# A change to a kernel

A Trainium2 kernel in Tile for eight cores. Each change is traced through the code before it is run; then its result is given, and at the end why.

## The inputs

From the reference program:

~~~python
kernel_name = 'mk_xattn_seq_d2_seqx_r8_f164f6'
~~~

The reference program's inputs, by name, type and shape, before any split over the cores:

~~~text
x: bfloat16 [8, 256, 160]
ctx_768: bfloat16 [8, 512, 96]
L0_xattn_n1_g: bfloat16 [160]
L0_xattn_n1_b: bfloat16 [160]
L0_xattn_q1: bfloat16 [160, 160]
L0_xattn_k1: bfloat16 [160, 160]
L0_xattn_v1: bfloat16 [160, 160]
L0_xattn_o1_w: bfloat16 [160, 160]
L0_xattn_o1_b: bfloat16 [160]
L0_xattn_n2_g: bfloat16 [160]
L0_xattn_n2_b: bfloat16 [160]
L0_xattn_q2: bfloat16 [160, 160]
L0_xattn_k2: bfloat16 [96, 160]
L0_xattn_v2: bfloat16 [96, 160]
L0_xattn_o2_w: bfloat16 [160, 160]
L0_xattn_o2_b: bfloat16 [160]
L0_xattn_n3_g: bfloat16 [160]
L0_xattn_n3_b: bfloat16 [160]
L0_xattn_ff_w1: bfloat16 [160, 1280]
L0_xattn_ff_b1: bfloat16 [1280]
L0_xattn_ff_w2: bfloat16 [640, 160]
L0_xattn_ff_b2: bfloat16 [160]
L1_xattn_Wq: bfloat16 [160, 160]
L1_xattn_Wk: bfloat16 [96, 160]
L1_xattn_Wv: bfloat16 [96, 160]
L1_xattn_Wq_ca: bfloat16 [4, 160]
L1_xattn_Wk_ca: bfloat16 [96, 160]
L1_xattn_Wv_ca: bfloat16 [96, 160]
L1_xattn_Wout: bfloat16 [160, 160]
L1_xattn_b_out: bfloat16 [160]
~~~

## The kernel

This version passes the check below. Parts that the changes do not touch are left out, as marked.

~~~python
from concourse import mybir
import concourse.bass as bass
BF = mybir.dt.bfloat16
F32 = mybir.dt.float32
I32 = mybir.dt.int32
ACTF = mybir.ActivationFunctionType
ALU = mybir.AluOpType
AX = mybir.AxisListType
ET = mybir.EngineType
def input_shard_spec():
    b = ("core_a", "core_b", "hbm")
    return {"x": (b, None, None), "ctx_768": (b, None, None)}
def kernel(tc, ins, outs):
    nc = tc.nc
    out = outs[0]
    L0 = lambda n: ins["L0_xattn_" + n]
    L1 = lambda n: ins["L1_xattn_" + n]
    S8 = 8.0 ** -0.5
    S20 = 20.0 ** -0.5
    G = nc.gpsimd
    V = nc.vector
    A = nc.scalar
    with (
        tc.tile_pool(name="sb", bufs=1) as sb,
        tc.tile_pool(name="pp", bufs=4) as pp,
        tc.psum_pool(name="ps", bufs=1) as psp,
    ):
        def T(name, shape, dt=BF):
            return sb.tile(shape, dt, name=name)
        cnt = [0, 0]
        def PB(bank, shape, dt=F32):
            cnt[0] += 1
            return psp.tile(shape, dt, name="b%d_%d" % (bank, cnt[0]), offset=2048 * bank)
        def MS(shape, dt=F32):
            return PB(7, shape, dt)
        def AV(shape=(128, 512), dt=F32):
            return PB(6, list(shape), dt)
        def SC():
            cnt[1] ^= 1
            return PB(3 - 3 * cnt[1], [128, 3, 512])
        def mm(o, l, r, start=True, stop=True, **kw):
            nc.tensor.matmul(o, l, r, start=start, stop=stop, **kw)
        with tc.manual_schedule(engines={ET.PE, ET.DVE, ET.Activation, ET.Pool}):
            def wload(name, src, bias=None):
                t = T(name, [81 if bias is not None else 80, 2, src.shape[1]])
                SP.dma_start(out=t[0:80], in_=src.rearrange("(k p) n -> p k n", p=80))
                if bias is not None:
                    SP.dma_start(out=t[80:81, 1, :], in_=bias.rearrange("(o n) -> o n", o=1))
                return t
            def gbload(n):
                t = T(n + "gb_b", [80, 2, 2])
                with nc.allow_non_contiguous_dma(reason="tiny"):
                    SP.dma_start(out=t[:, 0, :], in_=L0(n + "_g").rearrange("(k p) -> p k", p=80))
                    SP.dma_start(out=t[:, 1, :], in_=L0(n + "_b").rearrange("(k p) -> p k", p=80))
                return t, T(n + "gb", [80, 2, 2], F32)
            def load(name, src):
                t = T(name, list(src.shape))
                SP.dma_start(out=t[:], in_=src[:, :])
                return t
            SP = nc.sync
# ... lines 61 to 107 left out
            def ln_stats(xin, n):
                st = T("st" + n, [128, 6], F32)
                mv = T("mv" + n, [128, 2], F32)
                rs = T("rs" + n, [128, 1], F32)
                V.bn_stats(st[:], xin)
                V.bn_aggr(mv[:], st[:])
                V.tensor_scalar(rs[:], mv[:, 1:2], 1e-5, None, ALU.add)
                G.tensor_tensor(rs[:], rs[:], nhalf[:], ALU.pow)
                return mv, rs
            def ln_norm(xin, n, mv, rs):
                xn = T("xn" + n, [128, 160])
                V.tensor_scalar(xn[:], xin, mv[:, 0:1], rs[:, 0:1], ALU.subtract, ALU.mult)
                return xn
            def transp80(src, pt, ident_n=128):
                for k in range(2):
                    nc.tensor.transpose(pt[:, k, :], src[:, 80 * k:80 * k + 80], ident[:ident_n, :ident_n])
            def ln_hT(xn, gb, hT, cols, banks):
                if len(banks) == 1:
                    pt = PB(banks[0], [80, 2, 128], BF)
# ... lines 127 to 137 left out
            def rep(w, name):
                r = T(name, [80, 2, 4, 32])
                G.tensor_copy(r[:], w[0:80, :, None, 128:160].to_broadcast([80, 2, 4, 32]))
                reps[id(w)] = r
            def wblk(w, k, blk):
                if blk == 0:
                    return w[0:80, k, 0:128]
                return reps[id(w)][:, k].rearrange("p a b -> p (a b)")
            def projT(ps, w, blk, hT, cols):
                for k in range(2):
                    mm(ps, wblk(w, k, blk), hT[0:80, k, cols], start=(k == 0), stop=(k == 1))
            def qmask(ps, dst):
                V.tensor_tensor(dst, ps[:, None, :].to_broadcast([128, 4, 128]),
                                mask[:, :, None].to_broadcast([128, 4, 128]), ALU.mult)
# ... lines 152 to 185 left out
            qmask(pq1[:], qm1[0][:, 1])
            cnt[1] = 1
            def front():
                ps = MS([128, 256])
                projT(ps[:], k1, 1, h1T, slice(0, 256))
                V.tensor_copy(kT1[:, 1, :], ps[:])
                ps = AV([128, 320])
                for jt in range(2):
                    for k in range(2):
                        mm(ps[:, 160 * jt:160 * jt + 160], h1T[:, k, 128 * jt:128 * jt + 128], v1[0:80, k, :], start=(k == 0), stop=(k == 1))
                V.tensor_copy(va1[:, :, :, 0:8], ps[:].rearrange("p (t h d) -> p t h d", t=2, d=8))
            def rest1():
                for blk in range(2):
                    ps = MS([128, 128])
                    projT(ps[:], q1, blk, h1T, h1)
                    qmask(ps[:], qm1[1][:, blk])
                    yield 1
                ps = MS([128, 512])
                mm(ps[:], k2r[:].rearrange("p a b -> p (a b)"), ctxT[:])
                V.tensor_copy(kT2[:, 1, :], ps[:])
                yield 1
                for c in range(2):
                    ps = MS([128, 320])
                    for t in range(2):
                        mm(ps[:, 160 * t:160 * t + 160], ctxT[:, 128 * (2 * c + t):128 * (2 * c + t) + 128], v2[:])
                    V.tensor_copy(va2[:, 2 * c:2 * c + 2, :, 0:8], ps[:].rearrange("p (t h d) -> p t h d", t=2, d=8))
                    if c == 0:
                        yield 1
            class Att:
                def __init__(self, units, smat, avmat, scale, fin):
                    self.units, self.smat, self.avmat, self.scale, self.fin = units, smat, avmat, scale, fin
                    self.av, self.first = None, True
            tasks = []
            def spawn(gen, at=None):
                try:
                    t = [gen, next(gen), at is not None]
                    tasks.insert(len(tasks) if at is None else at, t)
                    return t
                except StopIteration:
                    pass
            def step(t):
                try:
                    t[1] = next(t[0])
                except StopIteration:
                    tasks.remove(t)
            def pull():
                free, ran = True, False
                for i, t in enumerate(list(tasks)):
                    if t[1] > 0:
                        t[1] -= 1
                        if i == 0 and t[1] < 2:
                            free = False
                    elif free and not ran:
                        step(t)
                        ran = True
            def lazy(gen):
                yield 0
                yield from gen
            def finish(t):
                while t in tasks:
                    step(t)
            def finish_all():
                while tasks:
                    step(tasks[0])
            def groups_of(a):
                gs = [a.units[i:i + 3] for i in range(0, len(a.units), 3)]
                return [Group(a, us, i == len(gs) - 1) for i, us in enumerate(gs)]
            class Group:
                def __init__(self, a, us, last):
                    self.a, self.us, self.last = a, us, last
                def scores(self):
                    self.sc = SC()
                    for s, u in enumerate(self.us):
                        self.a.smat(u, self.sc[:, s, :])
                def consume(self):
                    self.p = pp.tile([128, 3, 512], BF, name="p")
                    m = len(self.us)
                    A.activation(self.p[:, 0:m, :], self.sc[:, 0:m, :], ACTF.Exp, scale=self.a.scale)
                def post(self):
                    a = self.a
                    if a.av is None:
                        a.av = AV([128, 512], F32)
                    for s, u in enumerate(self.us):
                        a.avmat(u, self.p[:, s, :], a)
                    if self.last:
                        spawn(a.fin(a.av), sum(t[2] for t in tasks))
            def stream(items, pre=None, hooks={}):
                n = len(items)
                for it in items[0:2]:
                    it.scores()
                if pre:
                    pre()
                for g, it in enumerate(items):
                    it.consume()
                    last = getattr(it, "last", False)
                    if last:
                        it.post()
                    if g + 2 < n:
                        items[g + 2].scores()
                    if not last and not (g + 1 < n and getattr(items[g + 1], "last", False)):
                        pull()
                    if not last:
                        it.post()
                    if g < n - 1 and not (getattr(items[g + 1], "last", False)):
                        pull()
                    if g in hooks:
                        hooks[g]()
            def attn8(qm, kT, va, njt, fin):
                units = []
                for kk in range(njt):
                    units += [(rg, kk, rg, 0) for rg in range(4)]
                units += [(4, jt, jt % 4, 1) for jt in range(njt)]
                def smat(u, o):
                    g, jt, rg, blk = u
                    r = slice(32 * rg, 32 * rg + 32)
                    mm(o, kT[r, blk, 128 * jt:128 * jt + 128], qm[r, blk, :, :].rearrange("p a b -> p (a b)"))
                def avmat(u, p, a):
                    g, jt, rg, blk = u
                    for lh in range(4):
                        h = 4 * g + lh
                        mm(a.av[:, 9 * h:9 * h + 9], p[:, 128 * lh:128 * lh + 128], va[:, jt, h, :],
                           start=a.first, stop=True, skip_group_check=True)
                        a.first = False
                return Att(units, smat, avmat, S8, fin)
            def norm(av, H, d, n, P=128):
                a3 = av[:P, 0:H * (d + 1)].rearrange("p (h e) -> p h e", e=d + 1)
                rl = T("rl" + n, [P, H], F32)
                V.reciprocal(rl[:], a3[:, :, d])
                o = T("on" + n, [P, H, d])
                V.tensor_tensor(o[:], a3[:, :, 0:d], rl[:, :, None].to_broadcast([P, H, d]), ALU.mult)
                return o[:].rearrange("p h e -> p (h e)")
# ... lines 317 to 319 left out
            def gap20(w, name, rows):
                g = T(name, [rows, 8, 32])
                G.memset(g[:], 0.0)
                G.tensor_copy(g[:, :, 0:20], w[:].rearrange("p (h d) -> p h d", d=20))
                return g[:].rearrange("p h e -> p (h e)")
# ... lines 325 to 331 left out
            E = T("E", [96, 2, 128])
# ... lines 333 to 346 left out
            G.memset(xg[:], 0.0)
            G.memset(xg[:, :, :, 20:21], 1.0)
            qcn = T("qcn", [96, 8, 32])
            qcT = T("qcT", [128, 2, 96])
            wqT = T("wqT", [80, 2, 160])
            kb = T("kb", [80, 2, 8, 4])
            vb = T("vb", [80, 2, 8, 4])
            Mt = T("Mt", [80, 2, 32])
            Nt = T("Nt", [32, 160])
            wqcag = gap20(wqca, "wqcag", 4)
            caT = ctxT[:].rearrange("p (t j) -> p t j", j=128)[:, :, 127]
            oTs = {}
            for n in ("10", "11", "20", "21", "30", "31"):
                oTs[n] = T("oT" + n, [81, 2, 128])
                G.memset(oTs[n][64:81, 1, :], 1.0)
            def otrans(o, n):
                pt = MS([80, 2, 128], BF)
                transp80(o, pt)
                V.tensor_copy(oTs[n][0:80], pt[:])
                return oTs[n]
            def oproj(oT, w, res, xo):
                ps = MS([128, 160])
                mm(ps[:], oT[0:80, 0, :], w[0:80, 0, :], True, False)
                mm(ps[:], oT[0:81, 1, :], w[0:81, 1, :], False, True)
                V.tensor_tensor(xo, ps[:], res, ALU.add)
            def chain(av, n, w, res, xo, gb, gbb, hT, banks, lazily=False):
                if lazily:
                    yield 0
                o = norm(av, 20, 8, n)
                yield 1
                oT = otrans(o, n)
                yield 0
                oproj(oT, w, res, xo)
                mv, rs = ln_stats(xo, n + "n")
                if gbb is not None:
                    V.tensor_copy(gb[:], gbb[:])
                yield 3
                xn = ln_norm(xo, n + "n", mv, rs)
                ln_hT(xn, gb, hT, slice(0, 128), banks)
                yield 0
            x1 = [T("x1%d" % h, [128, 160], F32) for h in range(2)]
            x2 = [T("x2%d" % h, [128, 160], F32) for h in range(2)]
            x3 = [T("x3%d" % h, [128, 160], F32) for h in range(2)]
            h2T = [T("h2T%d" % h, [80, 2, 128]) for h in range(2)]
            qm2 = [T("qm2%d" % h, [128, 2, 4, 128]) for h in range(2)]
# ... lines 392 to 395 left out
            def chain1(hf):
                def f(av):
                    yield from chain(av, "1%d" % hf, o1, x[:, hf, :], x1[hf][:], gb2, gb2b if hf == 0 else None, h2T[hf], ((7, 2), (7,))[hf], hf == 1)
                    for blk in range(2):
                        ps = MS([128, 128])
                        projT(ps[:], q2, blk, h2T[hf], slice(0, 128))
                        qmask(ps[:], qm2[hf][:, blk])
                        if blk == 0:
                            chain1_ready.append(hf)
                            yield 1
                return f
            def chain2(hf):
                def f(av):
                    yield from chain(av, "2%d" % hf, o2, x1[hf][:], x2[hf][:], gb3, gb3b if hf == 0 else None, h3T[hf], ((7,), (7, 5))[hf])
                return f
            spawn_rest = lambda: (front(), spawn(lazy(rest1())))
            stream([g for hf in range(2) for g in groups_of(attn8(qm1[hf], kT1, va1, 2, chain1(hf)))], pre=spawn_rest)
            cA, cB = [t for t in tasks if t[2]]
            for t in [t for t in tasks if not t[2]]:
                finish(t)
            pks = [PB(b, [128, 512]) for b in (0, 1)]
            pvs = [PB(b, [128, 320]) for b in (3, 4)]
            pw = PB(5, [128, 320])
            for blk in range(2):
                mm(pks[blk][:], wkg[:, 128 * blk:128 * blk + 128], ctxT[:])
            for t in range(4):
                mm(pvs[t // 2][:, 160 * (t % 2):160 * (t % 2) + 160], ctxT[:, 128 * t:128 * t + 128], wv[:])
            for blk in range(2):
                A.copy(kT3[:, blk, :], pks[blk][:])
            A.copy(va3[:, 0:2, :, 0:20], pvs[0][:].rearrange("p (t h d) -> p t h d", t=2, d=20))
            step(cA)
            A.copy(va3[:, 2:4, :, 0:20], pvs[1][:].rearrange("p (t h d) -> p t h d", t=2, d=20))
            for blk in range(2):
                mm(pw[:, 160 * blk:160 * blk + 160], sel[:].rearrange("p a b -> p (a b)"), wq[:, blk, :])
            A.copy(wqg[:, :, :, 0:20], pw[:].rearrange("p (b h d) -> p b h d", b=2, d=20))
            step(cA)
            step(cB)
            cnt[1] = 0
            def prepare():
                ps = MS([96, 256])
                mm(ps[:], ca[:], wqcag)
                V.tensor_scalar(qcn[:].rearrange("p h e -> p (h e)"), ps[:], S20, None, ALU.mult)
                yield 1
                pt = MS([80, 2, 160], BF)
                for a in range(2):
                    for b in range(2):
                        nc.tensor.transpose(pt[:, a, 80 * b:80 * b + 80], wq[:, b, 80 * a:80 * a + 80], ident[:80, :80])
                V.tensor_copy(wqT[:], pt[:])
                yield 1
                pt = MS([128, 2, 96], BF)
                for blk in range(2):
                    nc.tensor.transpose(pt[:, blk, :], qcn[:, 4 * blk:4 * blk + 4, :].rearrange("p h e -> p (h e)"), ident[:96, :96])
                V.tensor_copy(qcT[:], pt[:])
                yield 1
                ps = MS([80, 2, 2, 4])
                for i, w in enumerate((wkca, wvca)):
                    for k in range(2):
                        mm(ps[:, i, k, :], w[:, 80 * k:80 * k + 80], caT)
                for i, dst in enumerate((kb, vb)):
                    V.tensor_tensor(dst[:], ps[:, i, :, None, :].to_broadcast([80, 2, 8, 4]),
                                    hmask[:, :, :, None].to_broadcast([80, 2, 8, 4]), ALU.mult)
                yield 1
                ps = MS([80, 512])
                for b in range(2):
                    for a in range(2):
                        mm(ps[:, 32 * b:32 * b + 32], wqT[:, a, 80 * b:80 * b + 80], kb[:, a, :, :].rearrange("p h t -> p (h t)"), start=(a == 0), stop=(a == 1))
                for a in range(2):
                    mm(ps[0:32, 64:224], vb[:, a, :, :].rearrange("p h t -> p (h t)"), wo[0:80, a, :], start=(a == 0), stop=(a == 1))
                V.tensor_scalar(Mt[:].rearrange("p a n -> p (a n)"), ps[:, 0:64], S20, None, ALU.mult)
                V.tensor_copy(Nt[:], ps[0:32, 64:224])
            class FF1:
                def __init__(self, hf, bank):
                    self.hf, self.g, self.a = hf, PB(bank, [128, 2, 512]), PB(bank + 2, [128, 512])
                    self.ge, self.ff = T("ge%d" % hf, [128, 640]), T("ff%d" % hf, [128, 640])
                def mms(self, lo, hi):
                    gf = self.g[:].rearrange("p a b -> p (a b)")
                    for i in range(lo, hi):
                        f = (5, 6, 7, 8, 9, 4, 0, 1, 2, 3)[i]
                        d = gf[:, 128 * i:128 * i + 128] if i < 6 else self.a[:, 128 * (i - 6):128 * (i - 6) + 128]
                        h = h3T[self.hf]
                        mm(d, w1[0:80, 0, 128 * f:128 * f + 128], h[0:80, 0, :], True, False)
                        mm(d, w1[0:81, 1, 128 * f:128 * f + 128], h[0:81, 1, :], False, True)
                def gelu(self):
                    A.activation(self.ge[:], self.g[:].rearrange("p a b -> p (a b)")[:, 0:640], ACTF.Gelu)
                def mult(self):
                    V.tensor_tensor(self.ff[:, 0:512], self.a[:], self.ge[:, 0:512], ALU.mult)
                    V.tensor_tensor(self.ff[:, 512:640], self.g[:, 1, 128:256], self.ge[:, 512:640], ALU.mult)
            xgT = T("xgT", [128, 2, 256])
            qT3 = T("qT3", [128, 2, 256])
            mnx = [T("mnx%d" % h, [96, 2, 4], F32) for h in range(2)]
            def ff2(hf, ff):
                ps = AV([128, 160], F32)
                mm(ps[:], h3T[hf][0:81, 1, :], b2z[:], True, False)
                for f in range(5):
                    mm(ps[:], ff[:, 128 * f:128 * f + 128], w2[:, f, :], start=False, stop=(f == 4))
                V.tensor_tensor(xg[:, hf, :, 0:20], ps[:].rearrange("p (h d) -> p h d", d=20),
                                x2[hf][:].rearrange("p (h d) -> p h d", d=20), ALU.add)
                return ps
            def xfinal(hf, ps):
                V.tensor_tensor(x3[hf][:], ps[:], x2[hf][:], ALU.add)
            def xtrans(hf, bank=7):
                cols = slice(128 * hf, 128 * hf + 128)
                pt = PB(bank, [128, 2, 128], BF)
                for blk in range(2):
                    nc.tensor.transpose(pt[:, blk, :], xg[:, hf, 4 * blk:4 * blk + 4, :].rearrange("p h e -> p (h e)"), ident[:])
                (A.copy if hf == 0 else V.tensor_copy)(xgT[:, :, cols], pt[:])
            def qproj3(hf):
                cols = slice(128 * hf, 128 * hf + 128)
                ps = MS([128, 2, 128])
                for cb in range(2):
                    for rb in range(2):
                        mm(ps[:, cb, :], wqg[:, rb, 4 * cb:4 * cb + 4, :].rearrange("p h e -> p (h e)"), xgT[:, rb, cols],
                           start=(rb == 0), stop=(rb == 1))
                V.tensor_copy(qT3[:, :, cols], ps[:])
            class CaMax:
                def __init__(self, hf, banks, before=None, after=None):
                    self.hf, self.banks, self.before, self.after = hf, banks, before, after
                def scores(self):
                    if self.before:
                        self.before()
                    cols = slice(128 * self.hf, 128 * self.hf + 128)
                    sc = PB(self.banks[0], [128, 3, 512])
                    ps = PB(self.banks[1], [96, 256])
                    for blk in range(2):
                        for lh in range(4):
                            r = slice(32 * lh, 32 * lh + 32)
                            d = sc[0:96, lh, 128 * blk:128 * blk + 128] if lh < 3 else ps[:, 128 * blk:128 * blk + 128]
                            mm(d, qcT[r, blk, :], xgT[r, blk, cols])
                    m = mnx[self.hf]
                    V.tensor_reduce(m[:, :, 0:3].rearrange("p b l -> p l b"), sc[0:96, :, 0:256].rearrange("p l (b j) -> p l b j", b=2),
                                    AX.X, ALU.max, negate=True)
                    V.tensor_reduce(m[:, :, 3], ps[:].rearrange("p (b j) -> p b j", b=2), AX.X, ALU.max, negate=True)
                    if self.after:
                        self.after()
                def consume(self):
                    cnt[1] ^= 1
                def post(self):
                    pass
            fA = []
            def early_ff():
                fA.append(FF1(0, 3 - 3 * (1 - cnt[1])))
                fA[0].mms(0, 2)
            spawn(lazy(prepare()))
            stream([g for hf in range(2) for g in groups_of(attn8(qm2[hf], kT2, va2, 4, chain2(hf)))], hooks={12: early_ff})
            for t in [t for t in tasks if not t[2]]:
                finish(t)
            cB = tasks[0]
            fA = fA[0]
            lo = 3 - 3 * (1 - cnt[1])
            fA.mms(2, 6)
            fA.gelu()
            step(cB)
            fA.mms(6, 10)
            step(cB)
            fA.mult()
            step(cB)
            ps = ff2(0, fA.ff)
            xfinal(0, ps)
            finish(cB)
            xtrans(0, lo)
            fB = FF1(1, 3 - lo)
            fB.mms(0, 3)
            CaMax(0, (lo, 6)).scores()
            qproj3(0)
            fB.mms(3, 6)
            fB.gelu()
            fB.mms(6, 10)
            fB.mult()
            ps = ff2(1, fB.ff)
            cnt[1] = (0 if lo == 0 else 1)
            p2T = T("p2T", [32, 256])
            qcm = T("qcm", [128, 2, 96])
            def ca_query():
                V.tensor_tensor(qcn[:, :, 20:21], mnx[0][:].rearrange("p b l -> p (b l)")[:, :, None],
                                mnx[1][:].rearrange("p b l -> p (b l)")[:, :, None], ALU.min)
                pt = MS([128, 2, 96], BF)
                for blk in range(2):
                    nc.tensor.transpose(pt[:, blk, :], qcn[:, 4 * blk:4 * blk + 4, :].rearrange("p h e -> p (h e)"), ident[:96, :96])
                V.tensor_copy(qcm[:], pt[:])
            ca_av = []
            class CaGroup:
                def __init__(self, hs, first):
                    self.hs, self.first = hs, first
                def scores(self):
                    self.sc = SC()
                    for blk in range(2):
                        for jt in range(2):
                            for s, lh in enumerate(self.hs):
                                r = slice(32 * lh, 32 * lh + 32)
                                c = 96 * (2 * blk + jt)
                                mm(self.sc[:, s, c:c + 96], xgT[r, blk, 128 * jt:128 * jt + 128], qcm[r, blk, :])
                def consume(self):
                    m = len(self.hs)
                    self.p = pp.tile([128, 3, 512], BF, name="p")
                    A.activation(self.p[:, 0:m, 0:384], self.sc[:, 0:m, 0:384], ACTF.Exp)
                def post(self):
                    first = self.first
                    if first:
                        ca_av.append(MS([96, 512]))
                    av = ca_av[0]
                    for s, lh in enumerate(self.hs):
                        for blk in range(2):
                            h = 4 * blk + lh
                            for jt in range(2):
                                c = 96 * (2 * blk + jt)
                                mm(av[0:96, 21 * h:21 * h + 21], self.p[:, s, c:c + 96], xg[:, jt, h, 0:21],
                                   start=first, stop=True, skip_group_check=True)
                                first = False
                    if not self.first:
                        ca_av.append(spawn(ca_tail(), 0))
            def ca_tail():
                c1 = norm(ca_av[0], 8, 20, "ca", 96)
                yield 0
                pt = MS([80, 2, 96], BF)
                transp80(c1, pt, 96)
                c1T = T("c1T", [80, 2, 96])
                V.tensor_copy(c1T[:], pt[:])
                yield 0
                p2s = MS([96, 8, 4])
                for k in range(2):
                    mm(p2s[:].rearrange("p h t -> p (h t)"), c1T[:, k, :], Mt[:, k, :], start=(k == 0), stop=(k == 1))
                mx = T("mx", [96, 8], F32)
                V.tensor_reduce(mx[:], p2s[:], AX.X, ALU.max)
                sd = T("sd", [96, 8, 4], F32)
                V.tensor_tensor(sd[:], p2s[:], mx[:, :, None].to_broadcast([96, 8, 4]), ALU.subtract)
                pe = T("pe", [96, 8, 4], F32)
                A.activation(pe[:], sd[:], ACTF.Exp)
                sm = T("sm", [96, 8], F32)
                V.tensor_reduce(sm[:], pe[:], AX.X, ALU.add)
                rsm = T("rsm", [96, 8], F32)
                V.reciprocal(rsm[:], sm[:])
                p2 = T("p2", [96, 8, 4])
                V.tensor_tensor(p2[:], pe[:], rsm[:, :, None].to_broadcast([96, 8, 4]), ALU.mult)
                yield 1
                pq = MS([32, 256])
                mm(pq[:], p2[:].rearrange("p h t -> p (h t)"), E[:].rearrange("p h j -> p (h j)"))
                V.tensor_copy(p2T[:], pq[:])
            mine = T("mine", [128, 2, 160])
            def attn20(hf, fin):
                cols = slice(128 * hf, 128 * hf + 128)
                def smat(h, o):
                    r = slice(32 * (h % 4), 32 * (h % 4) + 32)
                    for jt in range(4):
                        mm(o[:, 128 * jt:128 * jt + 128], kT3[r, h // 4, 128 * jt:128 * jt + 128], qT3[r, h // 4, cols])
                def avmat(h, p, a):
                    for jt in range(4):
                        mm(a.av[:, 21 * h:21 * h + 21], p[0:127, 128 * jt:128 * jt + 128], va3[0:127, jt, h, :],
                           start=a.first, stop=True, skip_group_check=True)
                        a.first = False
                return Att(list(range(8)), smat, avmat, S20, fin)
            def fin3(hf):
                def f(av):
                    o = norm(av, 8, 20, "3%d" % hf)
                    yield 0
                    oT = otrans(o, "3%d" % hf)
                    if hf == 0:
                        yield 0
                        oproj(oT, wo, x3[0][:], x3[0][:])
                return f
            gA, gB = [groups_of(attn20(hf, fin3(hf))) for hf in range(2)]
            smax = CaMax(1, (3 - lo, 7), lambda: (xtrans(1), xfinal(1, ps)), lambda: qproj3(1))
            c0, c1 = CaGroup((0, 1, 2), True), CaGroup((3,), False)
            c0s = c0.scores
            c0.scores = lambda: (ca_query(), c0s())
            stream([gA[0], smax, gA[1], gA[2], c0, c1] + gB)
            while tasks:
                for t in list(tasks):
                    step(t)
            pa, po = PB(0, [128, 160]), PB(1, [128, 160])
            oT = oTs["31"]
            mm(po[:], oT[0:80, 0, :], wo[0:80, 0, :], True, False)
            mm(po[:], oT[0:81, 1, :], wo[0:81, 1, :], False, False)
            mm(pa[:], p2T[:, 0:128], Nt[:])
            mm(po[:], p2T[:, 128:256], Nt[:], False, True)
            V.tensor_tensor(mine[:, 0, :], pa[:], x3[0][:], ALU.add)
            V.tensor_tensor(mine[:, 1, :], po[:], x3[1][:], ALU.add)
        every = T("every", [128, 8, 320])
        with tc.collective(replica_groups=[list(range(8))], shared_outs=[every[:]], sems=1) as cc:
            (recv,) = cc.sems
            inc = cc.remote_dma_broadcast_einops(every[:], mine[:].rearrange("p h d -> p (h d)"), remote_sem=recv,
                                                 repeat="R p f -> S p R f")
            cc.wait_inc(recv, inc, acquire=[every[:]])
        nc.sync.dma_start(out=out[:, :, :].rearrange("r (p h) d -> p r (h d)", h=2), in_=every[:])
~~~

## The check

Each version is built for the chip and then run in the instruction-level simulator with its race detector on. The run must end, and the outputs must be finite and agree with the reference within bounds. A version can fail by a data race, a semaphore race, a deadlock, NaN or inf, wrong values, a read of memory that it has not written, or a refusal by the build. The simulator fills memory that was never written with NaN and refuses most reads of bytes that still belong to an earlier tile. Tile gives a tile its slot at its first write; tiles of one tag take their slots in the order in which the code first writes them, while other ready work may be reordered; a deadlock over slots is found when the kernel is built. The race detector takes semaphore waits and drains, with what follows from them, as order. Queue order serves between TensorE's matmuls and transposes, except in the row-tile case below; on another engine it does not order a compute instruction's write after an earlier compute instruction's read, whatever the distance. It also counts as data races, when nothing orders them, two engines on one PSUM bank and 32-partition quadrant, reads included; two matmuls from different row tiles of one tiling mode into one bank and quadrant; and two Pool instructions in which different Q7 cores both read or both write the same 16 partitions, the cores being counted from each operand's start partition. A wait on an engine's compute instruction covers its earlier compute instructions. Most reads of SBUF or PSUM bytes last written under another tensor's name are refused, padding included.

## Change 1, to the kernel above

~~~diff
--- before.py
+++ after.py
@@ -203,14 +203,11 @@
                 ps = MS([128, 512])
                 mm(ps[:], k2r[:].rearrange("p a b -> p (a b)"), ctxT[:])
                 V.tensor_copy(kT2[:, 1, :], ps[:])
-                yield 1
-                for c in range(2):
-                    ps = MS([128, 320])
-                    for t in range(2):
-                        mm(ps[:, 160 * t:160 * t + 160], ctxT[:, 128 * (2 * c + t):128 * (2 * c + t) + 128], v2[:])
-                    V.tensor_copy(va2[:, 2 * c:2 * c + 2, :, 0:8], ps[:].rearrange("p (t h d) -> p t h d", t=2, d=8))
-                    if c == 0:
-                        yield 1
+            def values(bank, w, va, d, c, copy):
+                ps = PB(bank, [128, 320])
+                for t in range(2):
+                    mm(ps[:, 160 * t:160 * t + 160], ctxT[:, 128 * (2 * c + t):128 * (2 * c + t) + 128], w[:])
+                return lambda: copy(va[:, 2 * c:2 * c + 2, :, 0:d], ps[:].rearrange("p (t h d) -> p t h d", t=2, d=d))
             class Att:
                 def __init__(self, units, smat, avmat, scale, fin):
                     self.units, self.smat, self.avmat, self.scale, self.fin = units, smat, avmat, scale, fin
@@ -364,8 +361,8 @@
                 transp80(o, pt)
                 V.tensor_copy(oTs[n][0:80], pt[:])
                 return oTs[n]
-            def oproj(oT, w, res, xo):
-                ps = MS([128, 160])
+            def oproj(oT, w, res, xo, bank=7):
+                ps = PB(bank, [128, 160])
                 mm(ps[:], oT[0:80, 0, :], w[0:80, 0, :], True, False)
                 mm(ps[:], oT[0:81, 1, :], w[0:81, 1, :], False, True)
                 V.tensor_tensor(xo, ps[:], res, ALU.add)
@@ -373,7 +370,7 @@
                 if lazily:
                     yield 0
                 o = norm(av, 20, 8, n)
-                yield 1
+                yield 0
                 oT = otrans(o, n)
                 yield 0
                 oproj(oT, w, res, xo)
@@ -413,25 +410,28 @@
             cA, cB = [t for t in tasks if t[2]]
             for t in [t for t in tasks if not t[2]]:
                 finish(t)
-            pks = [PB(b, [128, 512]) for b in (0, 1)]
-            pvs = [PB(b, [128, 320]) for b in (3, 4)]
-            pw = PB(5, [128, 320])
-            for blk in range(2):
-                mm(pks[blk][:], wkg[:, 128 * blk:128 * blk + 128], ctxT[:])
-            for t in range(4):
-                mm(pvs[t // 2][:, 160 * (t % 2):160 * (t % 2) + 160], ctxT[:, 128 * t:128 * t + 128], wv[:])
-            for blk in range(2):
-                A.copy(kT3[:, blk, :], pks[blk][:])
-            A.copy(va3[:, 0:2, :, 0:20], pvs[0][:].rearrange("p (t h d) -> p t h d", t=2, d=20))
+            lo = 3 * cnt[1]
+            pks = [PB(lo + b, [128, 512]) for b in range(2)]
+            mm(pks[0][:], wkg[:, 0:128], ctxT[:])
             step(cA)
-            A.copy(va3[:, 2:4, :, 0:20], pvs[1][:].rearrange("p (t h d) -> p t h d", t=2, d=20))
-            for blk in range(2):
-                mm(pw[:, 160 * blk:160 * blk + 160], sel[:].rearrange("p a b -> p (a b)"), wq[:, blk, :])
-            A.copy(wqg[:, :, :, 0:20], pw[:].rearrange("p (b h d) -> p b h d", b=2, d=20))
+            A.copy(kT3[:, 0, :], pks[0][:])
             step(cA)
+            mm(pks[1][:], wkg[:, 128:256], ctxT[:])
+            A.copy(kT3[:, 1, :], pks[1][:])
+            values(lo + 2, v2, va2, 8, 0, A.copy)()
             step(cB)
-            cnt[1] = 0
+            cnt[1] ^= 1
             def prepare():
+                values(7, v2, va2, 8, 1, V.tensor_copy)()
+                yield 1
+                for c in range(2):
+                    values(7, wv, va3, 20, c, V.tensor_copy)()
+                    yield 1
+                ps = MS([128, 320])
+                for blk in range(2):
+                    mm(ps[:, 160 * blk:160 * blk + 160], sel[:].rearrange("p a b -> p (a b)"), wq[:, blk, :])
+                V.tensor_copy(wqg[:, :, :, 0:20], ps[:].rearrange("p (b h d) -> p b h d", b=2, d=20))
+                yield 1
                 ps = MS([96, 256])
                 mm(ps[:], ca[:], wqcag)
                 V.tensor_scalar(qcn[:].rearrange("p h e -> p (h e)"), ps[:], S20, None, ALU.mult)
@@ -479,6 +479,7 @@
                     A.activation(self.ge[:], self.g[:].rearrange("p a b -> p (a b)")[:, 0:640], ACTF.Gelu)
                 def mult(self):
                     V.tensor_tensor(self.ff[:, 0:512], self.a[:], self.ge[:, 0:512], ALU.mult)
+                def mult2(self):
                     V.tensor_tensor(self.ff[:, 512:640], self.g[:, 1, 128:256], self.ge[:, 512:640], ALU.mult)
             xgT = T("xgT", [128, 2, 256])
             qT3 = T("qT3", [128, 2, 256])
@@ -499,38 +500,22 @@
                 for blk in range(2):
                     nc.tensor.transpose(pt[:, blk, :], xg[:, hf, 4 * blk:4 * blk + 4, :].rearrange("p h e -> p (h e)"), ident[:])
                 (A.copy if hf == 0 else V.tensor_copy)(xgT[:, :, cols], pt[:])
-            def qproj3(hf):
+            def qproj3(hf, copy):
                 cols = slice(128 * hf, 128 * hf + 128)
                 ps = MS([128, 2, 128])
                 for cb in range(2):
                     for rb in range(2):
                         mm(ps[:, cb, :], wqg[:, rb, 4 * cb:4 * cb + 4, :].rearrange("p h e -> p (h e)"), xgT[:, rb, cols],
                            start=(rb == 0), stop=(rb == 1))
-                V.tensor_copy(qT3[:, :, cols], ps[:])
-            class CaMax:
-                def __init__(self, hf, banks, before=None, after=None):
-                    self.hf, self.banks, self.before, self.after = hf, banks, before, after
-                def scores(self):
-                    if self.before:
-                        self.before()
-                    cols = slice(128 * self.hf, 128 * self.hf + 128)
-                    sc = PB(self.banks[0], [128, 3, 512])
-                    ps = PB(self.banks[1], [96, 256])
-                    for blk in range(2):
-                        for lh in range(4):
-                            r = slice(32 * lh, 32 * lh + 32)
-                            d = sc[0:96, lh, 128 * blk:128 * blk + 128] if lh < 3 else ps[:, 128 * blk:128 * blk + 128]
-                            mm(d, qcT[r, blk, :], xgT[r, blk, cols])
-                    m = mnx[self.hf]
-                    V.tensor_reduce(m[:, :, 0:3].rearrange("p b l -> p l b"), sc[0:96, :, 0:256].rearrange("p l (b j) -> p l b j", b=2),
-                                    AX.X, ALU.max, negate=True)
-                    V.tensor_reduce(m[:, :, 3], ps[:].rearrange("p (b j) -> p b j", b=2), AX.X, ALU.max, negate=True)
-                    if self.after:
-                        self.after()
-                def consume(self):
-                    cnt[1] ^= 1
-                def post(self):
-                    pass
+                copy(qT3[:, :, cols], ps[:])
+            def ca_scores(hf, banks):
+                cols = slice(128 * hf, 128 * hf + 128)
+                ps = [PB(b, [96, 2, 128]) for b in banks]
+                for blk in range(2):
+                    for lh in range(4):
+                        r = slice(32 * lh, 32 * lh + 32)
+                        mm(ps[lh][:, blk, :], qcT[r, blk, :], xgT[r, blk, cols])
+                return [lambda lh=lh: V.tensor_reduce(mnx[hf][:, :, lh], ps[lh][:], AX.X, ALU.max, negate=True) for lh in range(4)]
             fA = []
             def early_ff():
                 fA.append(FF1(0, 3 - 3 * (1 - cnt[1])))
@@ -542,29 +527,53 @@
             cB = tasks[0]
             fA = fA[0]
             lo = 3 - 3 * (1 - cnt[1])
-            fA.mms(2, 6)
+            hi = 3 - lo
+            fA.mms(2, 5)
+            step(cB)
+            fA.mms(5, 6)
             fA.gelu()
+            fA.mms(6, 8)
             step(cB)
-            fA.mms(6, 10)
-            step(cB)
+            fA.mms(8, 10)
             fA.mult()
             step(cB)
+            fA.mult2()
             ps = ff2(0, fA.ff)
             xfinal(0, ps)
             finish(cB)
+            fB = FF1(1, hi)
+            fB.mms(0, 4)
             xtrans(0, lo)
-            fB = FF1(1, 3 - lo)
-            fB.mms(0, 3)
-            CaMax(0, (lo, 6)).scores()
-            qproj3(0)
-            fB.mms(3, 6)
+            fB.mms(4, 6)
             fB.gelu()
             fB.mms(6, 10)
             fB.mult()
-            ps = ff2(1, fB.ff)
-            cnt[1] = (0 if lo == 0 else 1)
+            fB.mult2()
+            m0 = ca_scores(0, (lo, lo + 1, lo + 2, 6))
+            qproj3(0, V.tensor_copy)
+            m0[0]()
+            m0[3]()
             p2T = T("p2T", [32, 256])
+            mine = T("mine", [128, 2, 160])
             qcm = T("qcm", [128, 2, 96])
+            class G3:
+                def __init__(self, hf, heads, bank):
+                    self.hf, self.heads = hf, heads
+                    cols = slice(128 * hf, 128 * hf + 128)
+                    self.sc = PB(bank, [128, 3, 512])
+                    for s, h in enumerate(heads):
+                        r = slice(32 * (h % 4), 32 * (h % 4) + 32)
+                        for jt in range(4):
+                            mm(self.sc[:, s, 128 * jt:128 * jt + 128], kT3[r, h // 4, 128 * jt:128 * jt + 128], qT3[r, h // 4, cols])
+                def exp(self):
+                    m = len(self.heads)
+                    self.p = pp.tile([128, 3, 512], BF, name="p")
+                    A.activation(self.p[:, 0:m, :], self.sc[:, 0:m, :], ACTF.Exp, scale=S20)
+                def av(self, av):
+                    for s, h in enumerate(self.heads):
+                        for jt in range(4):
+                            mm(av[:, 21 * h:21 * h + 21], self.p[0:127, s, 128 * jt:128 * jt + 128], va3[0:127, jt, h, :],
+                               start=(h == 0 and jt == 0), stop=True, skip_group_check=True)
             def ca_query():
                 V.tensor_tensor(qcn[:, :, 20:21], mnx[0][:].rearrange("p b l -> p (b l)")[:, :, None],
                                 mnx[1][:].rearrange("p b l -> p (b l)")[:, :, None], ALU.min)
@@ -572,102 +581,98 @@
                 for blk in range(2):
                     nc.tensor.transpose(pt[:, blk, :], qcn[:, 4 * blk:4 * blk + 4, :].rearrange("p h e -> p (h e)"), ident[:96, :96])
                 V.tensor_copy(qcm[:], pt[:])
-            ca_av = []
-            class CaGroup:
-                def __init__(self, hs, first):
-                    self.hs, self.first = hs, first
-                def scores(self):
-                    self.sc = SC()
-                    for blk in range(2):
-                        for jt in range(2):
-                            for s, lh in enumerate(self.hs):
-                                r = slice(32 * lh, 32 * lh + 32)
-                                c = 96 * (2 * blk + jt)
-                                mm(self.sc[:, s, c:c + 96], xgT[r, blk, 128 * jt:128 * jt + 128], qcm[r, blk, :])
-                def consume(self):
-                    m = len(self.hs)
-                    self.p = pp.tile([128, 3, 512], BF, name="p")
-                    A.activation(self.p[:, 0:m, 0:384], self.sc[:, 0:m, 0:384], ACTF.Exp)
-                def post(self):
-                    first = self.first
-                    if first:
-                        ca_av.append(MS([96, 512]))
-                    av = ca_av[0]
-                    for s, lh in enumerate(self.hs):
-                        for blk in range(2):
-                            h = 4 * blk + lh
-                            for jt in range(2):
-                                c = 96 * (2 * blk + jt)
-                                mm(av[0:96, 21 * h:21 * h + 21], self.p[:, s, c:c + 96], xg[:, jt, h, 0:21],
-                                   start=first, stop=True, skip_group_check=True)
-                                first = False
-                    if not self.first:
-                        ca_av.append(spawn(ca_tail(), 0))
-            def ca_tail():
-                c1 = norm(ca_av[0], 8, 20, "ca", 96)
-                yield 0
-                pt = MS([80, 2, 96], BF)
-                transp80(c1, pt, 96)
-                c1T = T("c1T", [80, 2, 96])
-                V.tensor_copy(c1T[:], pt[:])
-                yield 0
-                p2s = MS([96, 8, 4])
-                for k in range(2):
-                    mm(p2s[:].rearrange("p h t -> p (h t)"), c1T[:, k, :], Mt[:, k, :], start=(k == 0), stop=(k == 1))
-                mx = T("mx", [96, 8], F32)
-                V.tensor_reduce(mx[:], p2s[:], AX.X, ALU.max)
-                sd = T("sd", [96, 8, 4], F32)
-                V.tensor_tensor(sd[:], p2s[:], mx[:, :, None].to_broadcast([96, 8, 4]), ALU.subtract)
-                pe = T("pe", [96, 8, 4], F32)
-                A.activation(pe[:], sd[:], ACTF.Exp)
-                sm = T("sm", [96, 8], F32)
-                V.tensor_reduce(sm[:], pe[:], AX.X, ALU.add)
-                rsm = T("rsm", [96, 8], F32)
-                V.reciprocal(rsm[:], sm[:])
-                p2 = T("p2", [96, 8, 4])
-                V.tensor_tensor(p2[:], pe[:], rsm[:, :, None].to_broadcast([96, 8, 4]), ALU.mult)
-                yield 1
-                pq = MS([32, 256])
-                mm(pq[:], p2[:].rearrange("p h t -> p (h t)"), E[:].rearrange("p h j -> p (h j)"))
-                V.tensor_copy(p2T[:], pq[:])
-            mine = T("mine", [128, 2, 160])
-            def attn20(hf, fin):
-                cols = slice(128 * hf, 128 * hf + 128)
-                def smat(h, o):
-                    r = slice(32 * (h % 4), 32 * (h % 4) + 32)
-                    for jt in range(4):
-                        mm(o[:, 128 * jt:128 * jt + 128], kT3[r, h // 4, 128 * jt:128 * jt + 128], qT3[r, h // 4, cols])
-                def avmat(h, p, a):
-                    for jt in range(4):
-                        mm(a.av[:, 21 * h:21 * h + 21], p[0:127, 128 * jt:128 * jt + 128], va3[0:127, jt, h, :],
-                           start=a.first, stop=True, skip_group_check=True)
-                        a.first = False
-                return Att(list(range(8)), smat, avmat, S20, fin)
-            def fin3(hf):
-                def f(av):
-                    o = norm(av, 8, 20, "3%d" % hf)
-                    yield 0
-                    oT = otrans(o, "3%d" % hf)
-                    if hf == 0:
-                        yield 0
-                        oproj(oT, wo, x3[0][:], x3[0][:])
-                return f
-            gA, gB = [groups_of(attn20(hf, fin3(hf))) for hf in range(2)]
-            smax = CaMax(1, (3 - lo, 7), lambda: (xtrans(1), xfinal(1, ps)), lambda: qproj3(1))
-            c0, c1 = CaGroup((0, 1, 2), True), CaGroup((3,), False)
-            c0s = c0.scores
-            c0.scores = lambda: (ca_query(), c0s())
-            stream([gA[0], smax, gA[1], gA[2], c0, c1] + gB)
-            while tasks:
-                for t in list(tasks):
-                    step(t)
-            pa, po = PB(0, [128, 160]), PB(1, [128, 160])
+            def ca_av(av, p, lh, first):
+                for blk in range(2):
+                    h = 4 * blk + lh
+                    for jt in range(2):
+                        c = 96 * (2 * blk + jt)
+                        mm(av[0:96, 21 * h:21 * h + 21], p[:, c:c + 96], xg[:, jt, h, 0:21],
+                           start=first, stop=True, skip_group_check=True)
+                        first = False
+            ps = ff2(1, fB.ff)
+            a0 = G3(0, (0, 1, 2), lo)
+            a0.exp()
+            a1 = G3(0, (3, 4, 5), hi)
+            a1.exp()
+            xfinal(1, ps)
+            xtrans(1)
+            m0[1]()
+            m0[2]()
+            m1 = ca_scores(1, (lo, lo + 1, lo + 2, 6))
+            qproj3(1, A.copy)
+            for f in (m1[3], m1[0], m1[1], m1[2]):
+                f()
+            a2 = G3(0, (6, 7), hi)
+            a2.exp()
+            avA = AV()
+            a0.av(avA)
+            ca_query()
+            a1.av(avA)
+            s3, sm = PB(7, [128, 384]), PB(hi, [128, 3, 512])
+            for blk in range(2):
+                for jt in range(2):
+                    for lh in (3, 0, 1, 2):
+                        r = slice(32 * lh, 32 * lh + 32)
+                        c = 96 * (2 * blk + jt)
+                        d = s3[:, c:c + 96] if lh == 3 else sm[:, lh, c:c + 96]
+                        mm(d, xgT[r, blk, 128 * jt:128 * jt + 128], qcm[r, blk, :])
+            p3, pm = T("p3", [128, 384]), T("pm", [128, 3, 384])
+            A.activation(p3[:], s3[:], ACTF.Exp)
+            A.activation(pm[:], sm[:, :, 0:384], ACTF.Exp)
+            a2.av(avA)
+            o = norm(avA, 8, 20, "30")
+            b0 = G3(1, (0, 1, 2), lo)
+            b0.exp()
+            pt = PB(6, [80, 2, 128], BF)
+            transp80(o, pt)
+            V.tensor_copy(oTs["30"][0:80], pt[:])
+            cav = MS([96, 512])
+            ca_av(cav, p3, 3, True)
+            for lh in range(3):
+                ca_av(cav, pm[:, lh, :], lh, False)
+            b1 = G3(1, (3, 4, 5), hi)
+            c1 = norm(cav, 8, 20, "ca", 96)
+            oproj(oTs["30"], wo, x3[0][:], x3[0][:], 6)
+            b1.exp()
+            pt = MS([80, 2, 96], BF)
+            transp80(c1, pt, 96)
+            c1T = T("c1T", [80, 2, 96])
+            V.tensor_copy(c1T[:], pt[:])
+            avB = AV()
+            b0.av(avB)
+            p2s = MS([96, 8, 4])
+            for k in range(2):
+                mm(p2s[:].rearrange("p h t -> p (h t)"), c1T[:, k, :], Mt[:, k, :], start=(k == 0), stop=(k == 1))
+            mx = T("mx", [96, 8], F32)
+            V.tensor_reduce(mx[:], p2s[:], AX.X, ALU.max)
+            sd = T("sd", [96, 8, 4], F32)
+            V.tensor_tensor(sd[:], p2s[:], mx[:, :, None].to_broadcast([96, 8, 4]), ALU.subtract)
+            b2 = G3(1, (6, 7), lo)
+            pe = T("pe", [96, 8, 4], F32)
+            A.activation(pe[:], sd[:], ACTF.Exp)
+            b2.exp()
+            b1.av(avB)
+            sme = T("sme", [96, 8], F32)
+            V.tensor_reduce(sme[:], pe[:], AX.X, ALU.add)
+            rsm = T("rsm", [96, 8], F32)
+            V.reciprocal(rsm[:], sme[:])
+            p2 = T("p2", [96, 8, 4])
+            V.tensor_tensor(p2[:], pe[:], rsm[:, :, None].to_broadcast([96, 8, 4]), ALU.mult)
+            pq = MS([32, 256])
+            mm(pq[:], p2[:].rearrange("p h t -> p (h t)"), E[:].rearrange("p h j -> p (h j)"))
+            V.tensor_copy(p2T[:], pq[:])
+            pa, po = PB(hi, [128, 160]), PB(hi + 1, [128, 160])
+            mm(pa[:], p2T[:, 0:128], Nt[:])
+            V.tensor_tensor(mine[:, 0, :], pa[:], x3[0][:], ALU.add)
+            b2.av(avB)
+            o = norm(avB, 8, 20, "31")
+            pt = MS([80, 2, 128], BF)
+            transp80(o, pt)
             oT = oTs["31"]
+            V.tensor_copy(oT[0:80], pt[:])
             mm(po[:], oT[0:80, 0, :], wo[0:80, 0, :], True, False)
             mm(po[:], oT[0:81, 1, :], wo[0:81, 1, :], False, False)
-            mm(pa[:], p2T[:, 0:128], Nt[:])
             mm(po[:], p2T[:, 128:256], Nt[:], False, True)
-            V.tensor_tensor(mine[:, 0, :], pa[:], x3[0][:], ALU.add)
             V.tensor_tensor(mine[:, 1, :], po[:], x3[1][:], ALU.add)
         every = T("every", [128, 8, 320])
         with tc.collective(replica_groups=[list(range(8))], shared_outs=[every[:]], sems=1) as cc:
~~~

### Trace

1. Hunks, in the diff's order.
- `rest1` loses the va2 loop. `values(bank, w, va, d, c, copy)` takes one bank and returns its copy.
- `oproj` gains `bank=7`.
- `chain`: `yield 1` after `norm` becomes `yield 0`, which alters the pull pace.
- Between streams: `lo = 3 * cnt[1]`, pks in lo and lo+1, va2 c=0 in lo+2, `cnt[1] ^= 1`. `prepare` gains va2 c=1, both va3 halves and wqg, all in bank 7.
- `mult` is split into `mult` and `mult2`. `qproj3` takes a copy function.
- `CaMax` becomes `ca_scores(hf, banks)`: four tiles in four banks, returning four deferred `tensor_reduce` closures.
- The FF section is reordered. `G3`, `ca_av` and a straight-line tail replace the third stream. Banks lo..lo+2, hi..hi+2, 6 and 7 are used.

2. Bank parity. `cnt[1] = 1` before the first stream. `attn8` with njt=2 has 10 units, so 4 groups per half and 8 `SC()` calls: the first toggles to 0 (bank 3), the eighth to 1 (bank 0). So lo = 3 between the streams: pks in banks 3 and 4, values in 5. Group 7, the last user of bank 3, was consumed. The toggle gives 0, and the second stream starts at bank 0, as before.

3. Does the shorter yield break `cA, cB = ...` or the step counts? Stream 1: pulls are two at g=0, two at g=1, none at g=2, one at g=3, two each at g=4 and g=5, none at g=6 and g=7.
- `rest1` does blk 0 at g=0, blk 1 at g=1.
- At g=3 `chain1(0)` is spawned after `norm`; the pull does `otrans`. At g=4 pull 1 does `oproj` and yields 3; pull 2 lowers it to 2, leaves `free` true and finishes `rest1`. g=5 lowers it to 0.
- At g=7 `chain1(1)` is spawned lazily.

Both chains are alive, so the unpacking holds. The two `step(cA)` calls run `ln_hT` (banks 7 and 2; its middle is partly left out) and q2 blk 0. `step(cB)` runs `norm`, freeing bank 6. Closed.

4. Is va2 for jt=2,3 written before it is read? Stream 2 has 20 units per half, 7 groups; unit 8, in group 2, is the first with jt=2. Tasks: cA (count 1), cB (0), prepare (0).
- g=0: pull 1 lowers cA, pull 2 ends it.
- g=1: cB runs `otrans`, then `oproj`, yielding 3.
- g=2: pull 1 lowers cB to 2, `free` stays true, and prepare runs `values(7, v2, va2, 8, 1, V.tensor_copy)()`. Only then comes `it.post()` of group 2.

The write is recorded one call before the first reader. Closed by the pull standing before `if not last: it.post()`.

5. Is qm2[1] ready? cB runs `ln_hT` at g=3 pull 2 and blk 0 at g=4 pull 1. `items[7].scores()` comes at g=5. Blk 1 runs at g=6, and its first reader, item 12, is scored at g=10. Closed.

6. End of stream 2. prepare does va3 c=0 at g=8, c=1 at g=10 and wqg at g=11; `finish` completes the rest. `chain2(0)` writes h3T[0] at g=9, before the hook at g=12. After 14 `SC()` calls cnt[1] is 0, so `FF1(0, 0)` takes banks 0 to 2, lo = 0 and hi = 3. Item 12, the last user of bank 0, was consumed before the hook.

7. FF section. `step(cB)` three times gives `otrans`, `oproj` with statistics, and `ln_hT` on banks 7 and 5. Bank 5 belongs to nothing live, as fB is made after `finish(cB)`. `mult2` reads g columns 640:768, index i=5, written by `fA.mms(5, 6)`. `xtrans(0, lo)` comes after `fA.mult2()`, the last reader of fA's g. Closed.

8. `m0 = ca_scores(0, (lo, lo + 1, lo + 2, 6))` makes four tiles: ps[0] in bank 0, ps[1] in 1, ps[2] in 2, ps[3] in 6. Each bank takes one row tile (lh), so the row-tile hazard that the Trainium skill's PSUM page describes does not arise within this call. The reads are deferred. Only `m0[0]()` and `m0[3]()` follow at once; these release banks 0 and 6. So `ff2(1, fB.ff)` in bank 6 has its place.

9. What happens to banks 1 and 2 while `m0[1]` and `m0[2]` are pending? The order in the code is: `ps = ff2(1, fB.ff)`, `a0 = G3(0, (0, 1, 2), lo)`, `a0.exp()`, a1 in hi with its exp, `xfinal(1, ps)`, `xtrans(1)`, then `m0[1]()` and `m0[2]()`.
`G3.__init__` does `self.sc = PB(bank, [128, 3, 512])`. 3 × 512 fp32 is 6144 bytes at offset 0: banks 0, 1 and 2. Its matmuls write slot 0 in bank 0, slot 1 in bank 1, slot 2 in bank 2. That tile covers ps[1] and ps[2], both still to be read by VectorE.

10. Can the reads get ahead of a0? Its first write needs the whole 6 KiB, so it must wait for the release of ps[1] and ps[2], and each release follows its last reader, `m0[1]` and `m0[2]`. `tc.manual_schedule` names PE, DVE, Activation and Pool, so their code order is kept.
On VectorE, `m0[1]` stands behind `xfinal(1, ps)` and behind the copy of `xtrans(1)`: for hf=1, `(A.copy if hf == 0 else V.tensor_copy)` picks VectorE. That copy needs the two transposes on TensorE, which stand in TensorE's order after the matmuls of a0 and a1.
The cycle: a0's matmul waits for `m0[1]`; `m0[1]` waits behind the xtrans copy; the copy waits for the transposes; the transposes wait behind a0's matmul. No instruction in it can go first. If placement at a fixed offset did not wait for the release, `m0[1]` would instead read bytes that a0 wrote under its own name, which the simulator refuses.

11. Does it depend on parity? With lo = 3 the same tiles would meet in banks 4 and 5, since both calls use the same `lo`. It happens on every run.

12. Remaining places. `m1 = ca_scores(1, (lo, lo + 1, lo + 2, 6))` follows `a0.exp()` and `xfinal(1, ps)`, and all four of its closures run before avA and b0. `sm` in hi follows `a2.exp()`; `s3` in bank 7 follows the copy of `ca_query`. Each lh has its own bank there. The bank-6 `pt` follows `norm(avA, ...)`, and avB follows the `oproj` in bank 6. `pa` and `po` in hi and hi+1 follow `b1.exp()`. `p2s`, `pq` and the last `pt` take bank 7 in turn after their readers. No second overlap shows.

13. Forecast: the one fault is a0 taking banks lo to lo+2 while two deferred maxima still hold lo+1 and lo+2, with VectorE's order placing those reads behind TensorE work that follows a0. With slots given at first write, that is a cycle that the build should find. A refused stale read is the lesser alternative, should fixed offsets not wait.

Verdict before the run: it deadlocks (chance of passing: 4 in 100).

### Result

The version deadlocked.

~~~text
concourse.bass_interp.DeadlockException: Deadlock detected!
Tile b0_83_986 (needed by I-987, InstMatmult from kernel.py::42) is waiting for a slot of tag 'offset=0 bytes=6144 bufs=1 align_bytes=32' of pool 'ps' (bufs=1); live tiles on the bytes of that tag's free slots: b1_78_956, b2_79_957.
If tiles on the same bytes must be live at the same time, give one of them other bytes, for example with offset= or a larger ring window.
Core 0, ins I-988, InstMatmult from kernel.py::42 deadlocked waiting for instruction I-987, InstMatmult from kernel.py::42 to start in instruction I-988
Core 0, ins I-989, InstMatmult from kernel.py::42 deadlocked waiting for instruction I-988, InstMatmult from kernel.py::42 to start in instruction I-989
~~~

## Trying a fix

Steps 9 and 10 found this fault. `b0_83_986` is `a0`'s 6144-byte tile at offset 0, first written by I-987. `b1_78_956` and `b2_79_957` are the score tiles for `m0[1]` and `m0[2]`; I-988 and I-989 queue behind. Both reads must precede `a0`, after `ff2`.

~~~diff
--- before.py
+++ after.py
@@ -591,4 +591,6 @@
                         first = False
             ps = ff2(1, fB.ff)
+            m0[1]()
+            m0[2]()
             a0 = G3(0, (0, 1, 2), lo)
             a0.exp()
@@ -597,6 +599,4 @@
             xfinal(1, ps)
             xtrans(1)
-            m0[1]()
-            m0[2]()
             m1 = ca_scores(1, (lo, lo + 1, lo + 2, 6))
             qproj3(1, A.copy)
~~~

Both maxima now stand behind only the VectorE add in `ff2`, whose matmuls precede `a0` on TensorE, so the cycle is cut. All four `mnx[0]` values are still written before `ca_query`. No tile is added and the later turns in banks lo, hi, 6 and 7 each follow a reader already in the code. The fifth and sixth `p` tiles follow the first two `av` calls. A hidden fault in the unrun tail is the remaining risk. Chance of passing: 88 in 100.

The patched version passed the check.

The pass confirms that cycle was the build's objection, and no second fault showed; the patched version was not run on a chip. The patch cures the fault and gives up deferring two maxima past `a0` and `a1`. "Both reads must precede `a0`, after `ff2`" overstates: the reads must run before `a0`'s first write, but nothing requires them to stand after `ff2`, and by the rule it is enough in the code that on VectorE they do not stand behind the copy of `xtrans(1)`. "behind only the VectorE add in `ff2`" is false: `m0[0]()`, `m0[3]()` and the copy of `qproj3` also stand ahead.

## Why change 1 failed

A tile waits at its first write until the tiles live on its bytes are released, and a release follows the last reader. The message shows the wait for the live tiles, and `tc.manual_schedule` in the code supplies the engine order that closes the circle. Before the change `CaMax.scores()` did both reductions itself before returning, so no score tile was left with a reader to come.

On a chip. The build stops while the instructions are being ordered, so no program exists and nothing reaches a chip.

The trace in hindsight. Step 9 found the overlap and step 10 decided the case. Recounted and found to hold: 4 groups per half in the first stream and 7 in the second, lo = 3 between the streams and lo = 0 afterwards, columns 640:768, and 6144 bytes. Step 2's "Group 7" holds if counted from one; counted from zero, as in steps 3 and 4, the last user of bank 3 in the first stream is group 6.

The result settles step 10's open alternative: placement at a fixed offset does wait for release, so no stale read came first. Step 11's other parity was not run. Step 3 touches `ln_hT`, partly left out, but the verdict does not rest on it. Step 12 saw no second overlap, and the patched version's pass agrees with it.

To carry over. When a change defers the reads of PSUM tiles into closures, find the next tile on those banks and check that every deferred read is issued before its first write, or at least does not stand on its engine behind work that waits, through its data or through engine order, for that later tile's matmuls.
